# A change to a kernel

A Trainium2 kernel in raw Bass for eight cores. Each change is traced through the code before it is run; then its result is given, and at the end why.

## The inputs

From the reference program:

~~~python
kernel_name = 'mk_flamingo_gated_d2_seqx_r4_c56b54'
~~~

The reference program's inputs, by name, type and shape, before any split over the cores:

~~~text
x: float32 [16, 112, 256]
ctx_768: float32 [16, 375, 192]
mask_BxS2_bk0: bool [16, 375]
g_xattn: float32 [2]
g_ffn: float32 [2]
L0_xattn_ln_x_g: float32 [192]
L0_xattn_ln_x_b: float32 [192]
L0_xattn_ln_l_g: float32 [256]
L0_xattn_ln_l_b: float32 [256]
L0_xattn_qn_g: float32 [64]
L0_xattn_kn_g: float32 [64]
L0_xattn_Wq: float32 [256, 256]
L0_xattn_Wkv: float32 [512, 192]
L0_xattn_Wlkv: float32 [512, 256]
L0_xattn_Wo: float32 [256, 256]
L0_xattn_bo: float32 [256]
L0_ffn_gate_query: float32 [16, 256]
L0_ffn_log_temp: float32 []
L0_ffn_w1: float32 [16, 256, 1024]
L0_ffn_b1: float32 [16, 1024]
L0_ffn_w2: float32 [16, 1024, 256]
L0_ffn_b2: float32 [16, 256]
L1_xattn_Wq: float32 [256, 256]
L1_xattn_bq: float32 [256]
L1_xattn_Wk: float32 [192, 256]
L1_xattn_bk: float32 [256]
L1_xattn_Wv: float32 [192, 256]
L1_xattn_bv: float32 [256]
L1_xattn_Wo: float32 [256, 256]
L1_xattn_bo: float32 [256]
L1_ffn_attn_norm_w: float32 [256]
L1_ffn_ffn_norm_w: float32 [256]
L1_ffn_wq: float32 [256, 256]
L1_ffn_wk: float32 [256, 256]
L1_ffn_wv: float32 [256, 256]
L1_ffn_wo: float32 [256, 256]
L1_ffn_router_w: float32 [256, 8]
L1_ffn_w1: float32 [8, 256, 512]
L1_ffn_w3: float32 [8, 256, 512]
L1_ffn_w2: float32 [8, 512, 256]
L1_ffn_freqs_cis: float32 [512, 16]
~~~

## The kernel

This version passes the check below. Parts that the changes do not touch are left out, as marked.

~~~python
from contextlib import ExitStack
import concourse.bass as bass
from concourse import mybir
F32 = mybir.dt.float32
F16 = mybir.dt.float16
U8 = mybir.dt.uint8
ALU = mybir.AluOpType
ACT = mybir.ActivationFunctionType
AX = mybir.AxisListType
CORES = 8
B_ALL = 16
B = B_ALL // CORES
S, D = 112, 256
C, CD = 375, 192
CT, CP = 3, 125
CF = CD // 2
DC = D // 128
H0, HD0 = 4, 64
KEYS0 = C + S
# ... lines 20 to 22 left out
E0, F0, CAP = 16, 1024, 64
# ... lines 24 to 32 left out
M_PIECES = {"xa1": range(0, 3), "sa": range(3, 3 * 4), "ex1": range(3 * 4, 3 * E1)}
LN_EPS = 1e-5
RMS_EPS = 1e-6
RMS_MIN_SQ = 1e-16
NEG = -1e9
MASKED = 1e30
COLS, ROWS = {}, {}
# ... lines 40 to 50 stand in the diff
    shape[axis] = n
    return ap.broadcast_to(shape)
class Chain:
    def __init__(self, eng, sem, base=0):
        self.eng, self.sem, self.base, self.n = eng, sem, base, 0
    def __call__(self, instruction):
        self.n += 1
        instruction.then_inc(self.sem, 1)
        self.eng.wait_ge(self.sem, self.base + self.n)
class Core:
    def __init__(self, nc, inputs, out):
        self.nc, self.inp, self.out = nc, inputs, out
# ... lines 63 to 71 left out
    def row(self, name, c=0, n=None, parts=S):
        at, width = ROWS[name]
        return self.rows[0:parts, at + c:at + c + (width - c if n is None else n)]
class Stage:
    def __init__(self, core, name):
        self.core, self.nc, self.name, self.stack = core, core.nc, name, ExitStack()
# ... lines 78 to 85 left out
        return self.stack.enter_context(self.nc.psum_tensor(f"{self.name}_{name}", [128, cols], dt))
    def sem(self, name):
        self.core.spent.append(self.nc.alloc_semaphore(name=f"{self.name}_{name}"))
        return self.core.spent[-1]
def after(eng, sem, value):
    if not (isinstance(value, int) and value <= 0):
        eng.wait_ge(sem, value)
# ... lines 93 to 121 stand in the diff
    banks = {("cT", b, j): f"score{j}" for b in range(B) for j in range(2)}
    banks.update({("xT", b, 0): f"ptb{b}" for b in range(B)})
    banks.update({("kT", 0, j): f"ptb{j}" for j in range(2)})
    banks.update({("qT", b, 0): f"outb{b}" for b in range(B)})
    banks.update({("pv", b, j): f"outb{b}" for b in range(B) for j in range(H0)})
    banks.update({("sc", b, j): f"score{j % 2}" for b in range(B) for j in range(H0)})
    banks.update({("pt", b, j): f"ptb{j % 2}" for b in range(B) for j in range(H0)})
# ... lines 129 to 132 left out
def xa0_at(what, b, j=0):
    return nth(XA0_PE, what, b, j)
def l0_xattn_stage(core):
    nc, inp = core.nc, core.inp
    def keep(name, shape, dt=F32):
        return core.stack.enter_context(nc.sbuf_tensor(name, shape, dt))
    core.stored = core.stack.enter_context(nc.semaphore("stored"))
    core.x = keep("x_tokens", [S, B, D])
    core.x_sums = keep("x_sums", [S, B, 6])
    core.ident = keep("ident", [128, 128])
    core.cols = keep("cols", [128, NCOLS])
    core.rows = keep("rows", [128, NROWS])
    core.half = keep("minus_half", [128, 64])
    core.identh = keep("ident_half", [128, 128], F16)
    core.gate_query = keep("gate_query", [128, DC, B, B * E0])
    core.gate = keep("gate_tanh", [128, 4])
    core.w_staged = core.w0_stack.enter_context(nc.sbuf_tensor("w0_staged", [128, STAGES, W0], F32))
    core.w_first = core.w0_stack.enter_context(nc.sbuf_tensor("w0_first", [128, RING, 2, W0], F16))
    core.w_second = core.w0_stack.enter_context(nc.sbuf_tensor("w0_second", [128, RING, W0], F32))
    with Stage(core, "xa0") as st:
# ... lines 153 to 155 left out
        xmom, xve, xrstd, xve2 = st.sb("xmom", [S, B, 2]), st.sb("xve", [S, B]), st.sb("xrstd", [S, B]), st.sb("xve2", [S, B])
        wkv = st.sb("wkv", [CF, 2, 2 * D])
        wl = st.sb("wl", [128, DC, 3 * D])
        wo = st.sb("wo", [128, DC, D])
        masks = st.sb("masks", [S, B, C], U8)
        maskadd = st.sb("maskadd", [S, B, KEYS0])
        bo = st.sb("bo", [S, D])
        gains = st.sb("gains", [S, HD0])
        cn = ctx
        xn = st.sb("xn", [S, B, D])
        cT = st.sb("cT", [CF, B, 2, C])
        xT = st.sb("xT", [128, B, DC, S])
        kv = st.sb("kv", [CP, B, CT, 2 * D])
        lat = st.sb("lat", [S, B, 3 * D])
        unit_k = st.sb("unit_k", [CP, B, CT, D])
        unit_kq = st.sb("unit_kq", [S, B, 2 * D])
        ssc, rrc = st.sb("ssc", [CP, B, CT * H0]), st.sb("rrc", [CP, B, CT * H0])
        ssl, rrl = st.sb("ssl", [S, B, 2 * H0]), st.sb("rrl", [S, B, 2 * H0])
        kc16, kl16 = st.sb("kc16", [CP, B, CT, H0, 2 * HD0], F16), st.sb("kl16", [S, B, H0, 2 * HD0], F16)
        q16, qlow = st.sb("q16", [S, B, H0, 2 * HD0], F16), st.sb("qlow", [S, B, H0, HD0], F16)
        kT = st.sb("kT", [128, B, H0, KEYS0], F16)
        qT, qlowT = st.sb("qT", [128, B, H0 * S], F16), st.sb("qlowT", [HD0, B, H0 * S], F16)
        scores = st.sb("scores", [S, 3, KEYS0])
# ... lines 179 to 182 left out
        diag = st.sb("diag", [S, 2, S])
        add = ctx[0:S, 0, :, :].rearrange("p t d -> p (t d)")[:, 0:D]
        headsT = st.sb("headsT", [128, B, DC, S])
        banks = {name: st.bank(name) for name in dict.fromkeys(XA0_BANKS.values())}
        (x_in, rows_in, cols_in, ident_in, wkv_in, wl_in, wo_in, mask_in, gate_ready, half_ready, stats, var_ready,
         rstd_ready, const, zeroed, cn_ready, cT_written, cT_ready, xn_ready, xT_written, xT_ready, kv_written, lat_written,
         kv_ready, lat_ready, sqc_ready, ssc_ready, sql_ready, ssl_ready, rr_step, rrc_ready, rrl_ready, unitc_ready,
         unitl_ready, highc, highl, lowc, lowl, kT_written, kT_act, kT_dve, qT_written,
         qT_ready, sc_written, scores_ready, probs_ready, rtotal_ready, diag_ready, pt_written, pT_act, pT_dve, pv_written,
         hT_ready, wo_written, x_updated, gate_query_in, gates_in) = (st.sem(n) for n in
            "x_in rows_in cols_in ident_in wkv_in wl_in wo_in mask_in gate_ready half_ready stats var_ready "
            "rstd_ready const zeroed cn_ready cT_written cT_ready xn_ready xT_written xT_ready kv_written lat_written "
            "kv_ready lat_ready sqc_ready ssc_ready sql_ready ssl_ready rr_step rrc_ready rrl_ready unitc_ready "
            "unitl_ready highc highl lowc lowl kT_written kT_act kT_dve qT_written "
            "qT_ready sc_written scores_ready probs_ready rtotal_ready diag_ready pt_written pT_act pT_dve pv_written "
            "hT_ready wo_written x_updated gate_query_in gates_in".split())
        ctx_in = [st.sem(f"ctx_in{b}") for b in range(B)]
        core.first_in = [st.sem(f"first_in{n}") for n in range(STAGES)]
        core.second_in = [st.sem(f"second_in{n}") for n in range(RING)]
        core.high = {engine: st.sem(f"high_{engine}") for engine in ("act", "dve")}
        core.low = st.sem("low")
        kT_ready = (kT_act, kT_dve)
        pT_ready = {"act": pT_act, "dve": pT_dve}
        at = xa0_at
        def bank_of(*event):
            return banks[XA0_BANKS[event]]
        def kT_bank(b, j):
            return bank_of("kT", b, j)[:].bitcast(F16)[:, 0:2 * (CT * (CP + 1) + S)].rearrange("p (h s) -> p h s", h=2)
        def kT_parts(b, j):
            to, of = kT[:, b, 2 * j:2 * j + 2, :], kT_bank(b, j)
            tiles = CT * (CP + 1)
            return ((to[:, :, 0:C].rearrange("p h (t s) -> p h t s", t=CT),
                     of[:, :, 0:tiles].rearrange("p h (t s) -> p h t s", t=CT)[:, :, :, 0:CP]),
                    (to[:, :, C:KEYS0], of[:, :, tiles:tiles + S]))
# ... lines 217 to 221 left out
        def per_head(a):
            return a.rearrange("p (h d) -> p h d", d=HD0)
        with nc.Block() as block:
            @block.sync
            def _(sp):
                def context(b):
                    sp.dma_start(ctx[:, b, :, :], inp["ctx"][b, :, :].rearrange("(t p) d -> p t d", p=CP))\
                      .then_inc(ctx_in[b], 16)
# ... lines 230 to 241 stand in the diff
                    sp.dma_start(core.gate_query[:, :, b, b * E0:(b + 1) * E0],
                                 inp["gate_query"].rearrange("(c p) n -> p c n", p=128)).then_inc(gate_query_in, 16)
                for e in range(1, STAGES):
                    load_first(core, sp, e)
                for e in range(RING):
                    load_second(core, sp, e)
                sp.wait_ge(gate_query_in, 16 * B)
            @block.gpsimd
            def _(pool):
                pool.memset(core.half[:], -0.5).then_inc(half_ready, 1)
                pool.wait_ge(half_ready, 1)
# ... lines 253 to 261 stand in the diff
                power(crstd[:, 1, :], cve[:, 1, :], CP, CT)
                for j in EARLY:
                    split_low(core, pool, j)
            @block.vector
            def _(dve):
                def moments(n, out, sums_of, xs):
                    for k, x in enumerate(xs):
# ... lines 269 to 275 left out
                dve.memset(core.gate_query[:], 0.0).then_inc(zeroed, 1)
                steps = 0
                for what, b, j in XA0_DVE:
                    if what == "moments":
                        dve.wait_ge(ctx_in[b], 16)
                        moments(steps, lambda t: cmom[:, b, t, :], lambda t: csums[:, b, t, :],
                                [ctx[:, b, t, :] for t in range(CT)])
# ... lines 283 to 289 stand in the diff
                    if what == "x" and j == 0:
                        dve.wait_ge(x_in, 16)
                        moments(steps, lambda n: xmom[:, n, :], lambda n: core.x_sums[:, n, :],
                                [core.x[:, n, :] for n in range(B)])
# ... lines 294 to 300 stand in the diff
                            dve.wait_ge(stats, steps)
                        dve.tensor_scalar(xve2[:], xve2[:], LN_EPS, None, ALU.add).then_inc(var_ready, 1)
                    if what == "identh":
                        dve.wait_ge(ident_in, 16)
                        dve.tensor_copy(core.identh[:], core.ident[:]).then_inc(const, 1)
                    if what == "xn":
                        if b == 0:
                            dve.wait_ge(rstd_ready, 3)
                            dve.tensor_tensor(xrstd[:], xrstd[:], xve2[:], ALU.mult).then_inc(stats, 1)
                            steps += 1
# ... lines 311 to 323 stand in the diff
                        sq, per = unit_k[:, b, j, :], ssc[:, b, j * H0:(j + 1) * H0]
                        dve.wait_ge(kv_ready, at("kv", b, j))
                        dve.tensor_tensor(sq, kv[:, b, j, 0:D], kv[:, b, j, 0:D], ALU.mult).then_inc(sqc_ready, 1)
                        dve.wait_ge(sqc_ready, CT * b + j + 1)
                        dve.tensor_reduce(per, sq.rearrange("p (h d) -> p h d", h=H0), AX.X, ALU.add).then_inc(ssc_ready, 1)
                        if j == CT - 1:
                            dve.wait_ge(ssc_ready, (CT + 1) * b + CT)
                            dve.tensor_scalar(ssc[:, b, :], ssc[:, b, :], 1.0 / HD0, RMS_MIN_SQ, ALU.mult, ALU.max)\
                               .then_inc(ssc_ready, 1)
                    if what == "ssl":
                        kq = lat[:, b, 0:2 * D]
                        dve.wait_ge(lat_ready, at("lat", b, 0))
                        dve.tensor_tensor(unit_kq[:, b, :], kq, kq, ALU.mult).then_inc(sql_ready, 1)
                        dve.wait_ge(sql_ready, b + 1)
                        dve.tensor_reduce(ssl[:, b, :], unit_kq[:, b, :].rearrange("p (h d) -> p h d", h=2 * H0), AX.X,
                                          ALU.add).then_inc(ssl_ready, 1)
                        dve.wait_ge(ssl_ready, 2 * b + 1)
                        dve.tensor_scalar(ssl[:, b, :], ssl[:, b, :], 1.0 / HD0, RMS_MIN_SQ, ALU.mult, ALU.max)\
                           .then_inc(ssl_ready, 1)
                    if what == "unc":
                        dve.wait_ge(rrc_ready, b + 1)
                        dve.tensor_tensor(unit_pair(b, j),
                                          kv[:, b, :, 0:D].rearrange("p t (h d) -> p t h d", h=H0)[:, :, 2 * j:2 * j + 2, :],
                                          widen(rrc[:, b, :].rearrange("p (t h) -> p t h", h=H0)[:, :, 2 * j:2 * j + 2], 3, HD0),
                                          ALU.mult).then_inc(unitc_ready, 1)
                    if what == "unl":
                        l3 = per_head(unit_kq[:, b, :])
                        dve.wait_ge(rrl_ready, b + 1)
                        dve.tensor_tensor(l3, per_head(lat[:, b, 0:2 * D]), widen(rrl[:, b, :], 2, HD0), ALU.mult)\
                           .then_inc(unitl_ready, 1)
                        dve.wait_ge(unitl_ready, 2 * b + 1)
                        dve.wait_ge(const, 2)
                        dve.tensor_tensor(l3[:, H0:2 * H0, :], l3[:, H0:2 * H0, :], widen(gains[:], 1, H0), ALU.mult)\
                           .then_inc(unitl_ready, 1)
                    if what == "lol":
                        l3 = per_head(unit_kq[:, b, :])
                        dve.wait_ge(highl, 2 * b + 1)
                        dve.tensor_tensor(kl16[:, b, :, HD0:2 * HD0], l3[:, 0:H0, :], kl16[:, b, :, 0:HD0], ALU.subtract)\
# ... lines 362 to 364 left out
                        dve.tensor_tensor(qlow[:, b, :, :], l3[:, H0:2 * H0, :], q16[:, b, :, 0:HD0], ALU.subtract)\
                           .then_inc(lowl, 1)
                    if what == "loc":
                        pair = kc16[:, b, :, 2 * j:2 * j + 2, :]
                        dve.wait_ge(highc, 2 * b + j + 1)
                        dve.tensor_tensor(pair[:, :, :, HD0:2 * HD0], unit_pair(b, j), pair[:, :, :, 0:HD0], ALU.subtract)\
                           .then_inc(lowc, 1)
                    if what == "kT" and j == 1:
                        dve.wait_ge(kT_written, at("kT", b, j))
                        for to, of in kT_parts(b, j):
                            dve.tensor_copy(to, of).then_inc(kT_dve, 1)
                    if what == "sc":
# ... lines 377 to 383 stand in the diff
                                                 op1=ALU.min, accum_out=top[:, b, j:j + 1]).then_inc(scores_ready, 1)
                    if what == "diag":
                        i = at("sc", b, j)
                        dve.wait_ge(probs_ready, i)
                        dve.reciprocal(rtotal[:, b, j:j + 1], total[:, b, j:j + 1]).then_inc(rtotal_ready, 1)
                        dve.wait_ge(rtotal_ready, i)
                        after(dve, pt_written, i - 2)
                        dve.tensor_scalar(diag[:, i % 2, :], core.ident[0:S, 0:S], rtotal[:, b, j:j + 1], None, ALU.mult)\
                           .then_inc(diag_ready, 1)
                    if what == "pt" and XA0_PT_BY[j] == "dve":
                        i = at("pt", b, j)
                        dve.wait_ge(pt_written, i)
# ... lines 396 to 401 stand in the diff
                        dve.wait_ge(x_updated, 2 * at("wo", b) - 1)
                        dve.tensor_tensor(core.x[:, b, :], core.x[:, b, :], add, ALU.add).then_inc(x_updated, 1)
                        dve.wait_ge(x_updated, 2 * at("wo", b))
                        dve.bn_stats(core.x_sums[:, b, :], core.x[:, b, :])
            @block.scalar
            def _(act):
                act.dma_start(core.x[:], inp["x"].rearrange("b s d -> s b d")).then_inc(x_in, 16)
                act.dma_start(core.rows[:, 0:4], inp["rows"][:, 0:4].broadcast_to([128, 4])).then_inc(gates_in, 16)
                act.dma_start(core.cols[:], inp["cols"]).then_inc(cols_in, 16)
                act.preload_act_table_set("exp_and_others")
                act.wait_ge(gates_in, 16)
                act.activation(core.gate[:], core.rows[:, 0:4], ACT.Tanh).then_inc(gate_ready, 1)
                act.preload_act_table_set("natural_log_exp_and_others")
                act.wait_ge(cols_in, 16)
                for what, b, j in XA0_ACT:
                    if what == "split":
                        split_high(core, act, EARLY[j])
                    if what == "cT":
                        act.wait_ge(cT_written, at("cT", b, j))
                        act.activation(cT[:, b, j, :], bank_of("cT", b, j)[0:CF, 0:C], ACT.Identity,
                                       scale=core.col("lnx_g", j, parts=CF),
                                       bias=core.col("lnx_b", j, parts=CF)).then_inc(cT_ready, 1)
                    if what == "xT":
                        act.wait_ge(xT_written, at("xT", b))
# ... lines 426 to 428 left out
                    if what == "kv":
                        act.wait_ge(kv_written, at("kv", b, j))
                        act.activation(kv[:, b, j, :], bank_of("kv", b, j)[0:CP, :], ACT.Copy).then_inc(kv_ready, 1)
                    if what == "lat":
                        of = (slice(0, 2 * D), slice(2 * D, 3 * D))[j]
                        act.wait_ge(lat_written, at("lat", b, j))
                        act.activation(lat[:, b, of], bank_of("lat", b, j)[0:S, 0:of.stop - of.start], ACT.Copy)\
                           .then_inc(lat_ready, 1)
                    if what in ("rrc", "rrl"):
# ... lines 438 to 441 left out
                        act.wait_ge(rr_step, [e for e in XA0_ACT if e[0] in ("rrc", "rrl")].index((what, b, j)) + 1)
                        act.activation(rr[:, b, :], rr[:, b, :], ACT.Exp, scale=-0.5).then_inc(ready, 1)
                    if what == "hil":
                        l3 = per_head(unit_kq[:, b, :])
                        act.wait_ge(unitl_ready, 2 * b + 1)
                        act.activation(kl16[:, b, :, 0:HD0], l3[:, 0:H0, :], ACT.Copy).then_inc(highl, 1)
# ... lines 448 to 450 left out
                    if what == "hic":
                        act.wait_ge(unitc_ready, 2 * b + j + 1)
                        act.activation(kc16[:, b, :, 2 * j:2 * j + 2, 0:HD0], unit_pair(b, j), ACT.Copy).then_inc(highc, 1)
                    if what == "kT" and j == 0:
                        act.wait_ge(kT_written, at("kT", b, j))
                        for to, of in kT_parts(b, j):
                            act.activation(to, of, ACT.Copy).then_inc(kT_act, 1)
                    if what == "qT":
                        act.wait_ge(qT_written, at("qT", b))
                        both = bank_of("qT", b, 0)[:].bitcast(F16)
                        act.activation(qT[:, b, :], both[:, 0:H0 * S], ACT.Copy).then_inc(qT_ready, 1)
                        act.activation(qlowT[:, b, :], both[0:HD0, H0 * S:2 * H0 * S], ACT.Copy).then_inc(qT_ready, 1)
# ... lines 463 to 467 left out
                    if what == "pt" and XA0_PT_BY[j] == "act":
# ... lines 469 to 471 left out
                        act.activation(pT[:, i % 2, :], bank_of("pt", b, j)[0:CP, 0:4 * S], ACT.Copy).then_inc(pT_act, 1)
                    if what == "hT":
                        act.wait_ge(pv_written, at("pv", b, H0 - 1))
                        act.activation(headsT[:, b, :, :].rearrange("p c s -> p (c s)"), bank_of("pv", b, 0)[:, 0:DC * S],
                                       ACT.Copy).then_inc(hT_ready, 1)
            @block.tensor
            def _(pe):
                idc, ids = core.ident[0:CP, 0:CP], core.ident[0:S, 0:S]
                pe.wait_ge(ident_in, 16)
                def wait_read(what, b, j):
# ... lines 482 to 485 left out
                    elif what == "pv":
                        pe.wait_ge(hT_ready, b + 1)
# ... lines 488 to 492 left out
                for what, b, j in XA0_PE:
# ... lines 494 to 507 left out
                    if what == "kv":
                        pe.wait_ge(cT_ready, at("cT", b, 1))
# ... lines 510 to 515 left out
                    if what == "lat":
                        pe.wait_ge(xT_ready, DC * at("xT", b))
# ... lines 518 to 524 left out
                    if what == "kT":
                        pe.wait_ge(lowc, 2 * b + j + 1)
                        pe.wait_ge(lowl, 2 * b + 1)
                        pe.wait_ge(const, 1)
# ... lines 529 to 542 left out
                    if what == "sc":
# ... lines 544 to 548 left out
                        pe.matmul(o, qlowT[:, b, of], kT[0:HD0, b, j, :], start=False, stop=True).then_inc(sc_written, 1)
# ... lines 550 to 557 left out
                    if what == "pv":
                        i = at("pt", b, j)
                        pe.wait_ge(*pT_made(b, j))
                        pe.wait_ge(lat_ready, at("lat", b, 1))
                        pe.wait_ge(kv_ready, at("kv", b, CT - 1))
# ... lines 563 to 568 left out
                    if what == "wo":
                        pe.wait_ge(hT_ready, b + 1)
# ... lines 571 to 574 left out
                        last.then_inc(wo_written, 1)
def load_first(core, sp, e):
    if e >= STAGES:
        wait_split(core, sp, e - STAGES)
    sp.dma_start(core.w_staged[:, e % STAGES, :].rearrange("p (c f) -> p c f", f=F0),
                 core.inp["w1"][e, :, :].rearrange("(c p) f -> p c f", p=128)).then_inc(core.first_in[e % STAGES], 16)
def load_second(core, sp, e, used=None):
    if e >= RING:
        sp.wait_ge(used, e - RING + 1)
    sp.dma_start(core.w_second[:, e % RING, :].rearrange("p (c f) -> p c f", f=D),
                 core.inp["w2"][e, :, :].rearrange("(c p) f -> p c f", p=128)).then_inc(core.second_in[e % RING], 16)
def wait_split(core, eng, e):
    eng.wait_ge(core.low, (e + 1) * PIECES)
def split_high(core, eng, j, used=None):
# ... lines 589 to 593 left out
    to, staged = core.w_first[:, e % RING, 0, at], core.w_staged[:, e % STAGES, at]
# ... lines 595 to 615 left out
class ContextPrep:
    def __init__(self, core, st):
# ... lines 618 to 620 left out
        self.core, self.inp = core, core.inp
        core.k1, core.k2 = (keep(n, [128, B, H1 // HG, C], F16) for n in ("k1", "k2"))
        core.v = keep("v", [CP, B, CT, H1, 2 * VW], F16)
        core.xa1_wq, core.xa1_wo = (keep(n, [128, DC, D]) for n in ("xa1_wq", "xa1_wo"))
# ... lines 625 to 627 left out
        self.cT = st.sb("cT", [CF, B, 2, 2, C], F16)
        self.khi, self.klow = (st.sb(n, [128, 3, C], F16) for n in ("khi", "klow"))
        self.banks = [st.bank(f"front{n}") for n in range(FRONT_BANKS)]
        (self.wkv_in, self.ctx_in, self.rest_in, self.whi_ready, self.wlo_ready, self.ones_ready, self.cT_written, self.cT_hi,
         self.cT_lo, self.k_written, self.khi_ready, self.klow_ready, self.k2_ready, self.k1_ready, self.v_written, self.v_hi,
         self.v_lo) = (st.sem(n) for n in
# ... lines 634 to 639 left out
    def load(self, sp):
        sp.dma_start(self.wkv[:], self.inp["w1kv"].rearrange("(c p) n -> p c n", p=CF)).then_inc(self.wkv_in, 16)
# ... lines 642 to 644 left out
        for dst, src in ((self.core.xa1_wq, "w1q"), (self.core.xa1_wo, "w1o")):
            sp.dma_start(dst[:], self.inp[src].rearrange("(c p) n -> p c n", p=128)).then_inc(self.rest_in, 16)
    def pe(self, pe, event):
        what, b, j = event
        n = CTX_EVENTS.index(event)
        if n >= FRONT_BANKS:
            of = CTX_EVENTS[n - FRONT_BANKS]
            pe.wait_ge({"cT": self.cT_lo, "k": self.k1_ready, "v": self.v_lo}[of[0]], self.at(*of))
# ... lines 653 to 659 left out
        if what == "k":
            pe.wait_ge(self.cT_lo, self.at("cT", b, 1))
# ... lines 662 to 671 left out
    def act(self, act, event):
        what, b, j = event
        n, bank = self.at(*event), self.bank(event)
        if what == "cT":
            act.wait_ge(self.cT_written, n)
            act.activation(self.cT[:, b, j, 0, :], bank[0:CF, 0:C], ACT.Copy).then_inc(self.cT_hi, 1)
# ... lines 678 to 687 left out
        what, b, j = event
# ... lines 689 to 698 left out
        what, b, j = event
# ... lines 700 to 712 left out
def routing_stage(core, keep):
    nc, inp = core.nc, core.inp
    BE = B * E0
    BLK = 32
    PADDED = 4 * BLK
    core.norm_hi = keep("norm_hi", [S, B, D], F16)
    core.norm_lo = keep("norm_lo", [S, B, D], F16)
    core.place = keep("place", [S, BE])
    core.gates = keep("gates", [S, BE])
    core.b1 = keep("b1", [128, E0, F0 // 128])
    core.b2 = keep("b2", [128, E0, D])
    with Stage(core, "route") as st:
        core.biases_in = st.sem("biases_in")
        prep = ContextPrep(core, st)
        moments, ve, rstd = st.sb("moments", [S, B, 2]), st.sb("ve", [S, B]), st.sb("rstd", [S, B])
        xn = st.sb("xn", [S, B, D])
        xT = st.sb("xT", [128, B, DC * S])
        invt = st.sb("invt", [BE, 1])
        rows = st.sb("rows", [BE, PADDED])
# ... lines 732 to 744 left out
        (dve_step, normed, hi_ready, xT_written, xT_ready, logits_written, t_ready, u_ready,
         e_ready, s_ready, l_ready, v_ready, ul_ready, aff_ready, place_written, tscale, var_ready, rstd_ready) = (
            st.sem(n) for n in "dve_step normed hi_ready xT_written xT_ready logits_written t_ready u_ready "
            "e_ready s_ready l_ready v_ready ul_ready aff_ready place_written tscale var_ready rstd_ready".split())
        with nc.Block() as block:
            @block.sync
            def _(sp):
                prep.load(sp)
                sp.dma_start(core.b1[:].rearrange("p e f -> p (e f)"), inp["b1"]).then_inc(core.biases_in, 16)
# ... lines 754 to 759 left out
            def _(pool):
                pool.wait_ge(var_ready, 1)
                pool.tensor_tensor(rstd[:], ve[:], core.half[0:S, 0:B], ALU.pow).then_inc(rstd_ready, 1)
# ... lines 763 to 772 left out
            def _(dve):
# ... lines 774 to 777 left out
                dve.tensor_scalar(ve[:], moments[:, :, 1], LN_EPS, None, ALU.add).then_inc(var_ready, 1)
                dve.memset(rows[:], 0.0)
                dve.memset(ones[:], 1.0)
                dve.wait_ge(rstd_ready, 1)
# ... lines 782 to 785 left out
                dve.tensor_copy(core.norm_hi[:], xn[:]).then_inc(hi_ready, 1)
# ... lines 787 to 795 left out
                for i in range(SINKHORN):
# ... lines 797 to 806 left out
                    dve.tensor_reduce(um[:], rows[:, 0:S], AX.X, ALU.max, negate=True).then_inc(u_ready, 1)
# ... lines 808 to 832 left out
            def _(act):
                act.preload_act_table_set("natural_log_exp_and_others")
                act.activation(invt[:], core.row("log_temp", parts=BE), ACT.Exp, scale=-1.0).then_inc(tscale, 1)
                for b in range(B):
                    act.wait_ge(xT_written, B)
                    act.activation(xT[:, b, :], xTb[:, b * DC * S:(b + 1) * DC * S], ACT.Copy).then_inc(xT_ready, 1)
                act.wait_ge(prep.wkv_in, 16)
                act.activation(prep.wh[:], prep.wkv[:], ACT.Copy).then_inc(prep.whi_ready, 1)
                for i in range(SINKHORN):
# ... lines 842 to 849 left out
                    act.activation(v[:], rows[:, 0:S], ACT.Exp, bias=um[:], accum_out=us[:]).then_inc(v_ready, 1)
# ... lines 851 to 855 left out
                act.activation(aff[:], rows[:, 0:S], ACT.Exp).then_inc(aff_ready, 1)
# ... lines 857 to 879 left out
def experts0_stage(core, keep):
    nc = core.nc
    FC = F0 // 128
    SLOTS = B * CAP
# ... lines 884 to 886 left out
    with Stage(core, "ex0") as st:
# ... lines 888 to 891 left out
        xT = st.sb("xT", [128, 2, 2, DC, SLOTS], F16)
# ... lines 893 to 898 left out
        sc = [st.bank(f"sc{b}") for b in range(B)]
        pickTb = [bank[:].bitcast(F16) for bank in sc]
        (const, pick_ready, gat_written, xT_ready, gates_written, slot_gate_ready, pickT_written, pickT_ready,
         hid_written, h_ready, y_written, yf_ready, yhi_ready, ylo_ready, sc_written, x_updated) = (st.sem(n) for n in
# ... lines 903 to 905 left out
        with nc.Block() as block:
# ... lines 907 to 917 left out
            def _(dve):
                place = core.place[:].rearrange("p (b e) -> p e b", e=E0)
                for first, last in ((0, 1), (1, E0)):
                    n = last - first
                    dve.tensor_tensor(pick[:, first:last, :, :],
                                      core.row("iota").unsqueeze(1).unsqueeze(1).broadcast_to([S, n, B, CAP]),
                                      widen(place[:, first:last, :], 3, CAP), ALU.is_equal).then_inc(pick_ready, 1)
                gates = core.gates[:].unsqueeze(2)
                dve.tensor_copy(gates16[:, :, 0:1], gates).then_inc(const, 1)
                dve.wait_ge(const, 1)
                dve.tensor_tensor(gates16[:, :, 1:2], gates, gates16[:, :, 0:1], ALU.subtract).then_inc(const, 1)
# ... lines 929 to 954 left out
                for b in range(B):
                    dve.wait_ge(sc_written, E0)
                    dve.tensor_tensor(core.x[:, b, :], core.x[:, b, :], sc[b][0:S, 0:D], ALU.add).then_inc(x_updated, 1)
                for b in range(B):
                    dve.wait_ge(x_updated, b + 1)
# ... lines 960 to 994 left out
            def _(pe):
# ... lines 996 to 1040 left out
                for i in range(E0 + 2):
# ... lines 1042 to 1045 left out
                    if i == 0:
                        pe.wait_ge(const, 2)
# ... lines 1048 to 1067 left out
    def of(g, what, n=1, i=0):
# ... lines 1069 to 1084 left out
def l1_xattn_stage(core, keep):
    nc, inp = core.nc, core.inp
    NC = H1 // HG
    W = HG * S
    wq, wo, k1, k2, v = core.xa1_wq, core.xa1_wo, core.k1, core.k2, core.v
    core.s_wqk, core.s_wv = keep("s_wqk", [128, DC, 2 * D]), keep("s_wv", [128, DC, D])
    core.s_wo, core.router = keep("s_wo", [128, DC, D]), keep("router", [128, DC, E1])
    core.freqs = keep("freqs", [S, HD1])
    core.q1, core.q2 = (keep(n, [S, B, NC, HG * DIAGONAL], F16) for n in ("q1", "q2"))
    q1, q2 = core.q1, core.q2
    core.s_kk, core.s_v = keep("s_kk", [S, B, 2, H1 * PAD], F16), keep("s_v", [S, B, H1, 2 * VW], F16)
    core.causal_heads, core.ident_scaled = keep("causal_heads", [S, W], F16), keep("ident_scaled", [S, W], F16)
    with Stage(core, "xa1") as st:
        moments, ve, rstd = st.sb("moments", [S, B, 2]), st.sb("ve", [S, B]), st.sb("rstd", [S, B])
        bo, bq = st.sb("bo", [S, D]), st.sb("bq", [S, D])
        xn = st.sb("xn", [S, B, D])
        xT = st.sb("xT", [128, B, DC, S])
# ... lines 1102 to 1115 left out
        (sa_in, sa_zeroed, stats, var_ready, rstd_ready, const, zeroed_q1, zeroed_q2, normed, xT_written, xT_ready, q_written, q_step,
         q_ready, q1T_written, q1T_ready, max_written, m_ready, q2T_written, q2T_ready, st_written, probs_ready,
         ph_ready, pl_dve, pl_pool, pv_written, norm_step, heads_ready, hT_written, hT_ready, wo_written, x_updated) = (
            st.sem(n) for n in
# ... lines 1120 to 1122 left out
        def at(what, b, j=0):
# ... lines 1124 to 1143 left out
        with nc.Block() as block:
            @block.sync
            def _(sp):
                for dst, src in ((core.s_wqk, "s_wqk"), (core.s_wv, "s_wv"), (core.s_wo, "s_wo"), (core.router, "router")):
                    sp.dma_start(dst[:], inp[src].rearrange("(c p) n -> p c n", p=128)).then_inc(sa_in, 16)
                sp.dma_start(core.freqs[:], inp["freqs"][0:S, :]).then_inc(sa_in, 16)
                sp.dma_start(causal[:], inp["causal"]).then_inc(sa_in, 16)
# ... lines 1151 to 1153 left out
            def _(pool):
                pool.wait_ge(var_ready, 1)
                pool.tensor_tensor(rstd[:], ve[:], core.half[0:S, 0:B], ALU.pow).then_inc(rstd_ready, 1)
# ... lines 1157 to 1178 left out
            def _(dve):
# ... lines 1180 to 1183 left out
                dve.tensor_scalar(ve[:], moments[:, :, 1], LN_EPS, None, ALU.add).then_inc(var_ready, 1)
                dve.tensor_scalar(bq[:], core.row("bq1"), HD1 ** -0.5, None, ALU.mult).then_inc(const, 1)
                dve.tensor_scalar(bo[:], core.row("bo1"), core.gate[0:S, 1:2], None, ALU.mult).then_inc(const, 1)
                for what, b, j in XA1_ORDER:
                    if what in mix_read:
                        mix = mix_bank((what, b, j))
                    if what == "x":
                        dve.wait_ge(rstd_ready, 1)
# ... lines 1192 to 1196 left out
                    if what == "q":
                        n = at("q", b)
                        dve.wait_ge(q_written, n)
                        dve.wait_ge(const, 2)
# ... lines 1201 to 1228 left out
                    if what == "norm":
# ... lines 1230 to 1232 left out
                        dve.wait_ge(pv_written, at("pv", b, hs.stop - 1))
# ... lines 1234 to 1242 left out
                        dve.tensor_tensor(mine, mine, core.row("bv1").rearrange("p (h d) -> p h d", d=HD1)[:, hs, :], ALU.add)\
                           .then_inc(heads_ready, 1)
                    if what == "wo" and j == DC - 1:
                        n = at("wo", b, j)
                        dve.wait_ge(wo_written, n)
                        dve.scalar_tensor_tensor(out=add[:, b, :], in0=mix[0:S, 0:D], scalar=core.gate[0:S, 1:2],
                                                 in1=bo[:], op0=ALU.mult, op1=ALU.add).then_inc(x_updated, 1)
                        dve.wait_ge(x_updated, n - 1)
                        dve.tensor_tensor(core.x[:, b, :], core.x[:, b, :], add[:, b, :], ALU.add).then_inc(x_updated, 1)
                        dve.wait_ge(x_updated, n)
                        dve.bn_stats(core.x_sums[:, b, :], core.x[:, b, :])
            @block.scalar
            def _(act):
                act.preload_act_table_set("natural_log_exp_and_others")
                highs = iter(M_PIECES["xa1"])
                for what, b, j in XA1_ORDER:
# ... lines 1259 to 1279 left out
                    if what == "hT":
                        act.wait_ge(hT_written, at("hT", b, j))
                        act.activation(headsT[:, b, j, :], mix[:, 0:S], ACT.Copy).then_inc(hT_ready, 1)
            @block.tensor
            def _(pe):
                ids, idh = core.ident[0:S, 0:S], core.identh[0:S, 0:S]
                for what, b, j in XA1_ORDER:
                    if what in mix_read:
                        mix = mix_bank((what, b, j))
                    if (what, b, j) in XA1_MIX and XA1_MIX.index((what, b, j)) >= len(mixb):
                        w, b1, j1 = XA1_MIX[XA1_MIX.index((what, b, j)) - len(mixb)]
                        pe.wait_ge(mix_read[w], at(w, b1, DC - 1 if w == "wo" else j1))
# ... lines 1292 to 1336 left out
                    if what == "wo":
                        pe.wait_ge(hT_ready, at("hT", b, j))
                        pe.matmul(mix[0:S, 0:D], headsT[:, b, j, :], wo[:, j, :], start=(j == 0), stop=(j == DC - 1))\
                          .then_inc(wo_written, 1)
# ... lines 1341 to 1386 left out
def l1_self_attn_stage(core, keep):
    nc = core.nc
    NC = H1 // HG
    W = HG * S
    core.base = keep("base", [S, B, D])
    core.hT = keep("hT", [128, 2, DC, B * S], F16)
    core.logits = keep("logits", [S, B, E1])
    wqk, wv, wo, router, freqs = core.s_wqk, core.s_wv, core.s_wo, core.router, core.freqs
    q1, q2, kk, v = core.q1, core.q2, core.s_kk, core.s_v
    with Stage(core, "sa") as st:
        moments, ve, rstd, ms, rms = (st.sb("moments", [S, B, 2]), *(st.sb(n, [S, B]) for n in ("ve", "rstd", "ms", "rms")))
        cosr, sinr = st.sb("cosr", [S, HD1]), st.sb("sinr", [S, HD1])
        xr = st.sb("xr", [S, B, D])
        xT = st.sb("xT", [128, B, DC, S])
        t1, t2 = st.sb("t1", [S, B, 2 * D]), st.sb("t2", [S, B, 2 * D])
        qk = st.sb("qk", [S, B, 2, H1, HD1])
        kT = st.sb("kT", [128, B, 2, NC, S], F16)
# ... lines 1404 to 1426 left out
        def at(what, b, j=0):
            return nth(SA_ORDER, what, b, j)
        def bank_of(what, b, j=0):
# ... lines 1430 to 1536 left out
                        dve.tensor_tensor(core.base[:, b, :], core.base[:, b, :], bank_of("wo", b)[0:S, 0:D], ALU.add)\
# ... lines 1538 to 1697 left out
def experts1_stage(core, keep):
    nc = core.nc
    FC = F1 // 128
    W = B * S
    place_mixture(core, keep, E1)
    with Stage(core, "ex1") as st:
# ... lines 1704 to 1708 left out
        split = st.sb("split", [128, 2, 2, FC, W], F16)
# ... lines 1710 to 1843 left out
    core = Core(nc, inputs, out)
# ... lines 1845 to 1869 left out
def kernel(**inputs):
# ... lines 1871 to 1891 left out
    rows = {
# ... lines 1893 to 1911 left out
    for core in range(CORES):
# ... lines 1913 to 1937 left out
~~~

## The check

Each version is built for the chip and then run in the instruction-level simulator with its race detector on. The run must end, and the outputs must be finite and agree with the reference within bounds. A version can fail by a data race, a semaphore race, a deadlock, NaN or inf, wrong values, a read of memory that it has not written, or a refusal by the build. The simulator fills memory that was never written with NaN and refuses most reads of bytes that still belong to an earlier tile. The race detector takes semaphore waits and drains, with what follows from them, as order. Queue order serves between TensorE's matmuls and transposes, except in the row-tile case below; on another engine it does not order a compute instruction's write after an earlier compute instruction's read, whatever the distance. It also counts as data races, when nothing orders them, two engines on one PSUM bank and 32-partition quadrant, reads included; two matmuls from different row tiles of one tiling mode into one bank and quadrant; and two Pool instructions in which different Q7 cores both read or both write the same 16 partitions, the cores being counted from each operand's start partition. A wait on an engine's compute instruction covers its earlier compute instructions. Most reads of SBUF or PSUM bytes last written under another tensor's name are refused, padding included.

## Change 1, to the kernel above

~~~diff
--- before.py
+++ after.py
@@ -40,11 +40,13 @@
 for _name, _n in (("lnx_g", 2), ("lnx_b", 2), ("lnl_g", 2), ("lnl_b", 2),
                   ("bk", 4), ("pad_masks", 3), ("attn_w", 2), ("ffn_w", 2)):
     COLS[_name] = (sum(n for _, n in COLS.values()), _n)
-for _name, _n in (("g_xattn", 2), ("g_ffn", 2), ("log_temp", 1), ("bo0", D), ("bo1", D), ("bv1", D), ("bq1", D),
-                  ("iota", CAP), ("qn_g", HD0), ("kn_g", HD0)):
+for _name, _n in (("g_xattn", 2), ("g_ffn", 2), ("qn_g", HD0), ("kn_g", HD0), ("log_temp", 1), ("bo0", D), ("bo1", D),
+                  ("bv1", D), ("bq1", D), ("iota", CAP)):
     ROWS[_name] = (sum(n for _, n in ROWS.values()), _n)
 NCOLS = sum(n for _, n in COLS.values())
 NROWS = sum(n for _, n in ROWS.values())
+GAINS = slice(ROWS["qn_g"][0], ROWS["log_temp"][0])
+OTHERS = slice(ROWS["log_temp"][0], NROWS)
 def widen(ap, axis, n):
     ap = ap.unsqueeze(axis)
     shape = list(ap.shape)
@@ -93,29 +95,30 @@
 def nth(order, what, b, j=0):
     return [e for e in order if e[0] == what].index((what, b, j)) + 1
 XA0_PE = [
-    ("cT", 0, 0), ("cT", 0, 1), ("xT", 0, 0), ("kv", 0, 0), ("cT", 1, 0), ("cT", 1, 1), ("lat", 0, 0), ("kv", 0, 1),
-    ("kv", 0, 2), ("xT", 1, 0), ("kv", 1, 0), ("lat", 1, 0), ("lat", 0, 1), ("kT", 0, 0), ("kT", 0, 1), ("qT", 0, 0),
-    ("sc", 0, 0), ("sc", 0, 1), ("kv", 1, 1), ("pt", 0, 0), ("sc", 0, 2), ("kv", 1, 2), ("pv", 0, 0), ("pt", 0, 1),
+    ("cT", 0, 0), ("cT", 0, 1), ("xT", 0, 0), ("kv", 0, 0), ("kv", 0, 1), ("cT", 1, 0), ("cT", 1, 1), ("lat", 0, 0),
+    ("kv", 0, 2), ("kv", 1, 0), ("xT", 1, 0), ("kv", 1, 1), ("kT", 0, 0), ("kT", 0, 1), ("qT", 0, 0), ("lat", 1, 0),
+    ("lat", 0, 1), ("sc", 0, 0), ("sc", 0, 1), ("kv", 1, 2), ("pt", 0, 0), ("sc", 0, 2), ("pv", 0, 0), ("pt", 0, 1),
     ("sc", 0, 3), ("lat", 1, 1), ("pv", 0, 1), ("pt", 0, 2), ("pv", 0, 2), ("kT", 1, 0), ("kT", 1, 1), ("qT", 1, 0),
     ("pt", 0, 3), ("sc", 1, 0), ("sc", 1, 1), ("pv", 0, 3), ("pt", 1, 0), ("sc", 1, 2), ("wo", 0, 0), ("pv", 1, 0),
     ("pt", 1, 1), ("sc", 1, 3), ("pv", 1, 1), ("pt", 1, 2), ("pv", 1, 2), ("pt", 1, 3), ("pv", 1, 3), ("wo", 1, 0),
 ]
 XA0_ACT = [
-    ("cT", 0, 0), ("cT", 0, 1), ("xT", 0, 0), ("split", 0, 0), ("kv", 0, 0), ("cT", 1, 0), ("cT", 1, 1), ("lat", 0, 0),
-    ("split", 0, 1), ("rrl", 0, 0), ("kv", 0, 1), ("kv", 0, 2), ("hil", 0, 0), ("xT", 1, 0), ("rrc", 0, 0), ("kv", 1, 0),
-    ("hic", 0, 0), ("hic", 0, 1), ("lat", 1, 0), ("kT", 0, 0), ("qT", 0, 0), ("lat", 0, 1), ("rrl", 1, 0), ("sc", 0, 0),
-    ("kv", 1, 1), ("sc", 0, 1), ("kv", 1, 2), ("pt", 0, 0), ("sc", 0, 2), ("hil", 1, 0), ("lat", 1, 1), ("rrc", 1, 0),
+    ("cT", 0, 0), ("cT", 0, 1), ("xT", 0, 0), ("kv", 0, 0), ("kv", 0, 1), ("cT", 1, 0), ("cT", 1, 1), ("lat", 0, 0),
+    ("kv", 0, 2), ("rrl", 0, 0), ("rrc", 0, 0), ("kv", 1, 0), ("hil", 0, 0), ("hic", 0, 0), ("hic", 0, 1), ("xT", 1, 0),
+    ("kv", 1, 1), ("split", 0, 0), ("kT", 0, 0), ("qT", 0, 0), ("lat", 1, 0), ("lat", 0, 1), ("sc", 0, 0), ("kv", 1, 2),
+    ("sc", 0, 1), ("rrl", 1, 0), ("pt", 0, 0), ("sc", 0, 2), ("hil", 1, 0), ("rrc", 1, 0), ("split", 0, 1), ("lat", 1, 1),
     ("sc", 0, 3), ("pt", 0, 2), ("hic", 1, 0), ("hic", 1, 1), ("kT", 1, 0), ("qT", 1, 0), ("sc", 1, 0), ("sc", 1, 1),
     ("pt", 1, 0), ("hT", 0, 0), ("sc", 1, 2), ("sc", 1, 3), ("pt", 1, 2), ("hT", 1, 0),
 ]
 XA0_DVE = [
-    ("moments", 0, 0), ("x", 0, 0), ("cn", 0, 0), ("x", 0, 1), ("identh", 0, 0), ("xn", 0, 0), ("xn", 1, 0), ("moments", 1, 0),
-    ("cn", 1, 0), ("ssc", 0, 0), ("ssl", 0, 0), ("once", 0, 0), ("ssc", 0, 1), ("unl", 0, 0), ("ssc", 0, 2), ("lol", 0, 0),
-    ("unc", 0, 0), ("unc", 0, 1), ("loc", 0, 0), ("loc", 0, 1), ("kT", 0, 1), ("ssc", 1, 0), ("ssl", 1, 0), ("sc", 0, 0),
-    ("sc", 0, 1), ("unl", 1, 0), ("diag", 0, 0), ("ssc", 1, 1), ("sc", 0, 2), ("diag", 0, 1), ("ssc", 1, 2), ("pt", 0, 1),
-    ("lol", 1, 0), ("sc", 0, 3), ("diag", 0, 2), ("unc", 1, 0), ("unc", 1, 1), ("loc", 1, 0), ("loc", 1, 1), ("diag", 0, 3),
-    ("kT", 1, 1), ("pt", 0, 3), ("sc", 1, 0), ("sc", 1, 1), ("diag", 1, 0), ("sc", 1, 2), ("diag", 1, 1), ("wo", 0, 0),
-    ("pt", 1, 1), ("sc", 1, 3), ("diag", 1, 2), ("diag", 1, 3), ("pt", 1, 3), ("wo", 1, 0),
+    ("x", 0, 0), ("moments", 0, 0), ("x", 0, 1), ("cn", 0, 0), ("xn", 0, 0), ("xn", 1, 0), ("identh", 0, 0),
+    ("moments", 1, 0), ("cn", 1, 0), ("ssc", 0, 0), ("ssc", 0, 1), ("ssl", 0, 0), ("ssc", 0, 2), ("once", 0, 0),
+    ("unl", 0, 0), ("unc", 0, 0), ("unc", 0, 1), ("lol", 0, 0), ("loc", 0, 0), ("loc", 0, 1), ("once", 0, 1), ("kT", 0, 1),
+    ("ssc", 1, 0), ("ssc", 1, 1), ("sc", 0, 0), ("sc", 0, 1), ("ssl", 1, 0), ("diag", 0, 0), ("unl", 1, 0), ("ssc", 1, 2),
+    ("sc", 0, 2), ("diag", 0, 1), ("pt", 0, 1), ("lol", 1, 0), ("sc", 0, 3), ("diag", 0, 2), ("unc", 1, 0), ("unc", 1, 1),
+    ("loc", 1, 0), ("loc", 1, 1), ("diag", 0, 3), ("kT", 1, 1), ("pt", 0, 3), ("sc", 1, 0), ("sc", 1, 1), ("diag", 1, 0),
+    ("sc", 1, 2), ("diag", 1, 1), ("wo", 0, 0), ("pt", 1, 1), ("sc", 1, 3), ("diag", 1, 2), ("diag", 1, 3), ("pt", 1, 3),
+    ("wo", 1, 0),
 ]
 XA0_PT_BY = ("act", "dve", "act", "dve")
 def xa0_banks():
@@ -230,12 +233,15 @@
                 context(0)
                 sp.dma_start(core.ident[:], inp["ident"]).then_inc(ident_in, 16)
                 sp.dma_start(wkv[:], inp["w0kv"].rearrange("(c p) n -> p c n", p=CF)).then_inc(wkv_in, 16)
+                context(1)
                 sp.dma_start(wl[:], inp["w0l"].rearrange("(c p) n -> p c n", p=128)).then_inc(wl_in, 16)
-                context(1)
-                load_first(core, sp, 0)
+                sp.dma_start(core.rows[:, GAINS], inp["rows"][:, GAINS].broadcast_to([128, GAINS.stop - GAINS.start]))\
+                  .then_inc(rows_in, 16)
                 sp.dma_start(masks[:].rearrange("p b c -> p (b c)"), inp["mask"].broadcast_to([S, B * C]))\
                   .then_inc(mask_in, 16)
-                sp.dma_start(core.rows[:, 4:NROWS], inp["rows"][:, 4:NROWS].broadcast_to([128, NROWS - 4])).then_inc(rows_in, 16)
+                load_first(core, sp, 0)
+                sp.dma_start(core.rows[:, OTHERS], inp["rows"][:, OTHERS].broadcast_to([128, NROWS - OTHERS.start]))\
+                  .then_inc(rows_in, 16)
                 sp.dma_start(wo[:], inp["w0o"].rearrange("(c p) n -> p c n", p=128)).then_inc(wo_in, 16)
                 sp.wait_ge(zeroed, 1)
                 for b in range(B):
@@ -253,9 +259,9 @@
                 def power(out, x, parts, n):
                     pool.tensor_tensor(out, x, core.half[0:parts, 0:n], ALU.pow).then_inc(rstd_ready, 1)
                 pool.wait_ge(var_ready, 1)
+                power(xrstd[:], xve[:], S, B)
+                pool.wait_ge(var_ready, 2)
                 power(crstd[:, 0, :], cve[:, 0, :], CP, CT)
-                pool.wait_ge(var_ready, 2)
-                power(xrstd[:], xve[:], S, B)
                 pool.wait_ge(var_ready, 3)
                 power(xve2[:], xve2[:], S, B)
                 pool.wait_ge(var_ready, 4)
@@ -283,7 +289,7 @@
                         steps += 2
                         dve.tensor_scalar(cve[:, b, :], cmom[:, b, :, 1], LN_EPS, None, ALU.add).then_inc(var_ready, 1)
                     if what == "cn":
-                        dve.wait_ge(rstd_ready, 1 if b == 0 else 4)
+                        dve.wait_ge(rstd_ready, 2 if b == 0 else 4)
                         for t in range(CT):
                             dve.tensor_scalar(cn[:, b, t, :], ctx[:, b, t, :], cmom[:, b, t, 0:1], crstd[:, b, t:t + 1],
                                               ALU.subtract, ALU.mult).then_inc(cn_ready, 1)
@@ -294,7 +300,7 @@
                         steps += 2
                         dve.tensor_scalar(xve[:], xmom[:, :, 1], LN_EPS, None, ALU.add).then_inc(var_ready, 1)
                     if what == "x" and j == 1:
-                        dve.wait_ge(rstd_ready, 2)
+                        dve.wait_ge(rstd_ready, 1)
                         for x in (xmom[:, :, 1], xve2[:]):
                             dve.tensor_tensor(xve2[:], x, xrstd[:], ALU.mult).then_inc(stats, 1)
                             steps += 1
@@ -311,13 +317,12 @@
                             dve.wait_ge(stats, steps)
                         dve.tensor_scalar(xn[:, b, :], core.x[:, b, :], xmom[:, b, 0:1], xrstd[:, b:b + 1],
                                           ALU.subtract, ALU.mult).then_inc(xn_ready, 1)
-                    if what == "once":
-                        dve.memset(maskadd[:, :, C:KEYS0], 0.0)
-                        dve.wait_ge(gate_ready, 1)
+                    if what == "once" and j == 0:
                         dve.wait_ge(rows_in, 16)
                         dve.scalar_tensor_tensor(out=gains[:], in0=core.row("qn_g"), scalar=HD0 ** -0.5, in1=core.row("kn_g"),
                                                  op0=ALU.mult, op1=ALU.mult).then_inc(const, 1)
-                        dve.tensor_scalar(bo[:], core.row("bo0"), core.gate[0:S, 0:1], None, ALU.mult).then_inc(const, 1)
+                    if what == "once" and j == 1:
+                        dve.memset(maskadd[:, :, C:KEYS0], 0.0)
                         dve.wait_ge(mask_in, 16)
                         dve.tensor_scalar(maskadd[:, :, 0:C], masks[:], -1.0, MASKED, ALU.add, ALU.mult).then_inc(const, 1)
                     if what == "ssc":
@@ -377,7 +382,7 @@
                         i = at("sc", b, j)
                         dve.wait_ge(sc_written, i)
                         if i == 1:
-                            dve.wait_ge(const, 4)
+                            dve.wait_ge(const, 3)
                         after(dve, pt_written, i - 3)
                         dve.tensor_tensor_reduce(out=scores[:, i % 3, :], in0=bank_of("sc", b, j)[0:S, 0:KEYS0],
                                                  in1=maskadd[:, b, :], scale=-1.0, scalar=3e38, op0=ALU.add,
@@ -396,6 +401,11 @@
                         after(dve, pv_written, i - 2)
                         dve.tensor_copy(pT[:, i % 2, :], bank_of("pt", b, j)[0:CP, 0:4 * S]).then_inc(pT_dve, 1)
                     if what == "wo":
+                        if b == 0:
+                            dve.wait_ge(gate_ready, 1)
+                            dve.wait_ge(rows_in, 32)
+                            dve.tensor_scalar(bo[:], core.row("bo0"), core.gate[0:S, 0:1], None, ALU.mult).then_inc(const, 1)
+                            dve.wait_ge(const, 4)
                         dve.wait_ge(wo_written, at("wo", b))
                         dve.scalar_tensor_tensor(out=add, in0=bank_of("wo", b, 0)[0:S, 0:D], scalar=core.gate[0:S, 0:1],
                                                  in1=bo[:], op0=ALU.mult, op1=ALU.add).then_inc(x_updated, 1)
~~~

### Trace

1. Hunks in order.
 - `ROWS`: `qn_g`, `kn_g` move ahead of `log_temp`; new slices `GAINS` and `OTHERS`.
 - `XA0_PE`, `XA0_ACT`, `XA0_DVE`: reordered; `("once", 0, 0)` splits into j = 0 and j = 1.
 - SP: context(1) moves ahead of `wl`; the `rows` load becomes two DMAs, both on `rows_in`; `load_first(core, sp, 0)` sits between them.
 - Pool: `xrstd` now comes before `crstd[:, 0, :]`.
 - DVE "cn": waits `rstd_ready` 2 for b = 0. DVE "x" j = 1: waits 1.
 - DVE "once": gains under j = 0, mask work under j = 1; `bo` leaves.
 - DVE "sc": first wait on `const` is 3, was 4.
 - DVE "wo": for b = 0 waits `gate_ready` 1 and `rows_in` 32, writes `bo`, waits `const` 4.

2. Row layout. The new table gives g_xattn 0–1, g_ffn 2–3, qn_g 4–67, kn_g 68–131, log_temp 132, bo0 133–388, bo1 389–644, bv1 645–900, bq1 901–1156, iota 1157–1220, so `NROWS` = 1221. `GAINS` is 4:132 and `OTHERS` is 132:1221. With ACT's `core.rows[:, 0:4]` load they cover every column once. No DMA overlaps another's destination. How the host packs the `rows` array is left out.

3. Pool and DVE statistics. DVE order is x0, moments0, x1, cn0, xn0, xn1, identh, moments1, cn1. `var_ready` therefore reaches 1 with `xve`, 2 with `cve[:, 0, :]`, 3 with `xve2`, 4 with `cve[:, 1, :]`. Pool waits 1, 2, 3, 4 and powers those same four in that order. `rstd_ready` 1 means `xrstd`, 2 means `crstd[:, 0, :]`, 3 means `xve2`, 4 means `crstd[:, 1, :]`. "x" j = 1 waits 1 and reads `xrstd`; cn0 waits 2; xn0 waits 3; cn1 waits 4. Each wait names the right producer, and `steps` is a running count, so swapping x0 and moments0 keeps it consistent.

4. `const`. identh gives 1, gains 2, maskadd 3, bo 4, all from DVE. "unl" waits 2, after identh and once0 in the DVE list: both done. "kT" on PE waits 1, which is identh. The first "sc" waits 3, so `maskadd[:, :, 0:C]` is done; the memset of `maskadd[:, :, C:KEYS0]` was issued earlier on the same engine and is covered by that wait. "wo" waits 4 before reading `bo`. Closed.

5. Do the reordered lists keep per-kind numbers? PE kv order is 00, 01, 02, 10, 11, 12, as on ACT. lat is 00, 10, 01, 11 on both. xT, cT, sc and pt also match. `rr_step` order stays rrl0, rrc0, rrl1, rrc1. DVE ssc is 00, 01, 02, 10, 11, 12, matching `CT * b + j + 1`; `unc`, `hic` and `loc` each keep 00, 01, 10, 11.

6. Can the three lists lock? First trips: cn0 feeds cT00 and cT01, then ACT cT, xT0, kv00, kv01. cT10 needs cn1, which precedes every ssc in DVE. lat00, then kv02: ssc00, ssc01, ssl0 and ssc02 follow, so ACT's rrl0 and rrc0 proceed after kv02. ACT then reads kv10, which PE issues without needing any later DVE item except a free bank.
 Middle: ACT hil0 needs unl0 (rrl0, const 2); DVE unc0, unc1, lol0 (after hil0), loc0, loc1 (after hic). PE kT00 then has lowc and lowl. xT1 is evacuated by ACT before its kT00, which frees ptb1 for kT01. PE sc00, sc01 follow lat10 and lat01, both before sc00 in ACT.
 Later: DVE ssl1 needs lat_ready 2, already done. diag00 needs ACT sc00. ACT then runs kv12, which PE issues after sc01, before pt00. unl1 needs ACT rrl1, which follows sc01 and needs ssl1, done before diag00. ssc12 needs kv12. pt01 needs diag01, and lol1 needs hil1. lat11 on ACT stands before its sc03; PE issues lat11 after sc03, without waiting for ACT's sc03. The tail, from hic10 on, is unchanged. No cycle is visible. The kv, lat and kT(1) banks and most of `wait_read` are left out, so their bank waits cannot be traced.

7. Early split work. `split` 0 moves after kv11 and needs the first weight load. `load_first(core, sp, 0)` has `e >= STAGES` false, so SP does not block there. SP's later `sp.wait_ge(zeroed, 1)` is met by DVE's first memset. No stall.

8. `bo` in "wo". `core.gate` is ACT's Tanh output, `gate_ready` 1 is waited immediately before use. `bo0` columns 133–388 come from the `OTHERS` DMA, and `rows_in` 32 is the sum of both DMAs. Two times 16 and no third increment: 32 means both landed. Removing the earlier `gate_ready` wait from "once" exposes no printed reader, since the other use, the `scalar_tensor_tensor` in "wo", follows this wait.

9. `rows_in` at 16. SP issues
 `sp.dma_start(core.rows[:, GAINS], ...).then_inc(rows_in, 16)`, then the mask load, then `load_first(core, sp, 0)`, then
 `sp.dma_start(core.rows[:, OTHERS], ...).then_inc(rows_in, 16)`.
 DVE's once0 does `dve.wait_ge(rows_in, 16)` and reads `qn_g` and `kn_g`, columns 4–131. Does 16 mean that the `GAINS` load has landed? There is no `sp.wait_ge` between the two DMAs: the mask DMA and the weight DMA only issue. Nothing waited on by SP before `OTHERS` depends on DVE's once0 either; the first SP wait, on `zeroed`, comes after both. Both are in flight on one semaphore.

10. Does queue order on SP rescue it? The Trainium skill's DMA page says completion is not FIFO per issuing engine: a DMA's increments come from up to 16 engines separately, and HWDGE may post unused shares at once. It gives this exact case: with two DMAs in flight on one semaphore, a wait for the first's count can be met by early increments of the second. Here `rows_in >= 16` could be made of some `GAINS` increments and some `OTHERS` increments, or of all 16 of `OTHERS`. Only 32 is unambiguous. The wait of 16 in the former code had a single DMA behind it, so it was sound there.

11. Comparison with the neighbours. `ctx_in` is one semaphore per b and `first_in` one per slot, each waited separately. `gate_query_in` has B DMAs but the printed SP wait is `16 * B`, the full sum. `rows_in` is the only printed place where a partial sum of two unordered DMAs is waited on. The suspicion stands: a wait that different increments can meet. The read of `GAINS` columns is, by consequence, also not ordered after its DMA, but the root is the semaphore.

12. Weighing. The statistics order, `const` numbering and column split close on printed lines; the list order shows no cycle as far as the printed lines go. The single finding is `dve.wait_ge(rows_in, 16)` in once0 with two in-flight DMAs adding to `rows_in`; this does not depend on timing, since no schedule orders the two. The forecast is that the race detector reports a semaphore race on `rows_in`.

Verdict before the run: it fails with a semaphore race (chance of passing: 8 in 100).

### Result

The version failed with a semaphore race.

~~~text
SemaphoreRace: DVE (I-162) waits for semaphore $102 xa0_rows_in >= 16, which can be met by SP (I-57) (incremented it to 16) and also by SP (I-60) (incremented it to 32): on hardware the wait may pass after either.
~~~

## Trying a fix

Steps 9 and 10 found this fault. In the message, DVE's I-162 is the wait `dve.wait_ge(rows_in, 16)` under "once", and SP's I-57 and I-60 are the `GAINS` and `OTHERS` loads, both on `xa0_rows_in`. The `GAINS` load needs a semaphore of its own; that leaves SP free to issue onward.

~~~diff
--- before.py
+++ after.py
@@ -201,4 +201,5 @@
             "hT_ready wo_written x_updated gate_query_in gates_in".split())
         ctx_in = [st.sem(f"ctx_in{b}") for b in range(B)]
+        gains_in = st.sem("gains_in")
         core.first_in = [st.sem(f"first_in{n}") for n in range(STAGES)]
         core.second_in = [st.sem(f"second_in{n}") for n in range(RING)]
@@ -237,5 +238,5 @@
                 sp.dma_start(wl[:], inp["w0l"].rearrange("(c p) n -> p c n", p=128)).then_inc(wl_in, 16)
                 sp.dma_start(core.rows[:, GAINS], inp["rows"][:, GAINS].broadcast_to([128, GAINS.stop - GAINS.start]))\
-                  .then_inc(rows_in, 16)
+                  .then_inc(gains_in, 16)
                 sp.dma_start(masks[:].rearrange("p b c -> p (b c)"), inp["mask"].broadcast_to([S, B * C]))\
                   .then_inc(mask_in, 16)
@@ -319,5 +320,5 @@
                                           ALU.subtract, ALU.mult).then_inc(xn_ready, 1)
                     if what == "once" and j == 0:
-                        dve.wait_ge(rows_in, 16)
+                        dve.wait_ge(gains_in, 16)
                         dve.scalar_tensor_tensor(out=gains[:], in0=core.row("qn_g"), scalar=HD0 ** -0.5, in1=core.row("kn_g"),
                                                  op0=ALU.mult, op1=ALU.mult).then_inc(const, 1)
@@ -404,5 +405,5 @@
                         if b == 0:
                             dve.wait_ge(gate_ready, 1)
-                            dve.wait_ge(rows_in, 32)
+                            dve.wait_ge(rows_in, 16)
                             dve.tensor_scalar(bo[:], core.row("bo0"), core.gate[0:S, 0:1], None, ALU.mult).then_inc(const, 1)
                             dve.wait_ge(const, 4)
~~~

Each semaphore now has one DMA behind it, and 16 is its full sum, so neither wait can be met by the other load. The new risks are one more allocated semaphore, a left-out wait that still counts `rows_in` to 32, and a second fault in the reordered lists, whose bank waits for kv and lat are left out. The printed orders closed in the trace, so a pass is likely. Chance of passing: 87 in 100.

The patched version passed the check.

The run confirms that the patch cures the fault in the simulator; it was not run on a chip. It gives up only one more semaphore and keeps the split load and the reordered lists. The sentence before the patch that the `GAINS` load "needs a semaphore of its own" is too strict: a wait for 32 in `once` would also close the race, but it would make `once` wait for `OTHERS` too. The risk from left-out bank waits did not show.

## Why change 1 failed

The Trainium skill's DMA page gives the rule: two DMAs in flight on one semaphore can fill each other's count, since completion is not FIFO per issuing engine. Before the change, one DMA stood behind `rows_in`, so 16 was its full sum.

A chip could be harmed: the page reports stale partitions on trn2 in one test program from this sharing, and here `gains` could be built from columns that have not landed. Not run.

The trace in hindsight. The forecast was right, and steps 9 and 10, which hold, decided it. Step 6 rests partly on left-out lines, since most bank waits in `wait_read` are not printed; it says so. Step 11 says that `first_in` is "waited separately", but that wait is in left-out lines. The result settles the semaphore doubt. The patched version, with the same reordered lists, settles the lock doubt of step 6 for the simulator only. The trace named no second fault, and none showed.

To carry over. When two DMAs add to one semaphore, as when one load is split, check each wait below the full sum: unless the second DMA is issued after a wait for the first DMA's full count, give each its own semaphore or wait for the total.
